# A change to a kernel

A Trainium2 kernel in raw Bass. Each change is traced through the code before it is run; then its result is given, and at the end why.

## The kernel

This version passes the check below. Lines that stand in the diff are not repeated here, as marked.

~~~python
from contextlib import ExitStack
import numpy as np
import concourse.bass as bass
from concourse import mybir
F32 = mybir.dt.float32
F32R = mybir.dt.float32r
I32 = mybir.dt.int32
ALU = mybir.AluOpType
ACT = mybir.ActivationFunctionType
TABLES = 26
FEATURES = TABLES + 1
# ... lines 12 to 27 stand in the diff
        for g in range(SLOTS):
            for i in range(PAIR_PARTS):
                c = 4 * i + k
                if g >= FEATURES or c >= COLUMNS:
                    yield 32 * k + g, i, None, False
                elif c + 1 <= g <= c + 13:
                    yield 32 * k + g, i, (c, g), False
                elif c + COLUMNS < FEATURES and g != c + COLUMNS:
                    yield 32 * k + g, i, (min(g, c + COLUMNS), max(g, c + COLUMNS)), True
                else:
                    yield 32 * k + g, i, None, False
def pieces():
    whole = [(n * BLOCK, BLOCK) for n in range(7)]
    return whole + [(7 * BLOCK, UNIT), (7 * BLOCK + UNIT, UNIT)]
PIECES = pieces()
def pieces_through(sample):
    return sum(first + count <= sample for first, count in PIECES)
def units_of(turns):
    return [at for at in turns if isinstance(at, int)]
def rests_of(turns):
    return [int(at[1:]) for at in turns if isinstance(at, str)]
def dlrm_program(nc, ids, gathered_tables, hot_ids, hot_tables, dense, w_dense, w_pairs, w2, columns, late_rows, y):
    batch, dim = dense.shape
    P = 128
    tiles, units, blocks = batch // P, batch // UNIT, batch // BLOCK
    tile_blocks, quads = P // BLOCK, BLOCK // 4
    hidden1, hidden2 = w_pairs.shape[2], w2.shape[1]
# ... lines 55 to 63 stand in the diff
        def psum(name, shape):
# ... lines 65 to 74 stand in the diff
        pairs = sbuf("pairs", [P, 2, 2, PAIR_PARTS, P])
        late_sb = sbuf("late_sb", [P, PAIR_PARTS], I32)
        w_pairs_sb = sbuf("w_pairs_sb", [P, PAIR_PARTS, hidden1])
        w_dense_sb = sbuf("w_dense_sb", [P, 2, hidden1])
        w_dense_sum = sbuf("w_dense_sum", [P, hidden1])
        w2_sb = sbuf("w2_sb", [P, n1, hidden2])
        columns_sb = sbuf("columns_sb", [P, n1 + n2 + n2])
        b1_sb, b2_sb, w3_sb = columns_sb[:, 0:n1], columns_sb[:, n1:n1 + n2], columns_sb[:, n1 + n2:n1 + 2 * n2]
        hidden1_t = sbuf("hidden1_t", [P, n1, P])
# ... lines 84 to 94 stand in the diff
        rest_ps = psum("rest_ps", [P, 512])
        gram_ps = psum("gram_ps", [P, 2, quads, SLOTS])
        layer1_ps = psum("layer1_ps", [P, 512])
        layer2_ps = psum("layer2_ps", [P, 2, 512])
        ids_in, dense_in, rows_found = sem("ids_in"), sem("dense_in"), sem("rows_found")
        hot_in = [sem(f"hot_in{n}") for n in range(n_hot)]
        weights_in = sem("weights_in")
        w_dense_summed, start_zeroed = sem("w_dense_summed"), sem("start_zeroed")
        ident_zeroed, ident_made, row_ids_made = sem("ident_zeroed"), sem("ident_made"), sem("row_ids_made")
        hi_made, hi_banked, lo_made, distance_made = sem("hi_made"), sem("hi_banked"), sem("lo_made"), sem("distance_made")
        one_hot_dve, one_hot_act = sem("one_hot_dve"), sem("one_hot_act")
# ... lines 106 to 112 stand in the diff
        gram_done, pairs_act, pairs_dve, folded = sem("gram_done"), sem("pairs_act"), sem("pairs_dve"), sem("folded")
        layer1_done, layer1_out = sem("layer1_done"), sem("layer1_out")
        layer2_done, layer2_out, layer2_out_dve = sem("layer2_done"), sem("layer2_out"), sem("layer2_out_dve")
        layer3_done, y_out, y_stored = sem("layer3_done"), sem("y_out"), sem("y_stored")
        n_weight_loads = 5
        slots = features_t[:, :, :].rearrange("p b s -> p s b")
        first_gathered = 1 + n_hot
        first_rest = first_gathered + TOGETHER * GROUPS
        def ring_at(n):
            return n % RING * BLOCK
        def unit_columns(u):
            at = ring_at(u // 2) + u % 2 * UNIT
            return features_t[:, at:at + UNIT, first_gathered:first_rest]
        def turned_unit(u):
            return turn_ps[:, u % 2, :].rearrange("p (b s) -> p b s", s=TOGETHER * GROUPS)
        def pair_block(n, j, k):
            count = len(range(k, COLUMNS, 4))
            first, size = PIECES[n]
            b, nq = first % P + j, size // 4
            src = gram_ps[32 * j:32 * j + FEATURES, n % 2, 0:nq, 0:2 * COLUMNS].rearrange("p q (h c) -> p q h c", h=2)
# ... lines 133 to 141 stand in the diff
        last_layer1_at = [layer1_ps[:, 0:P], turn_ps[:, 0, 0:P], turn_ps[:, 1, 0:P], rest_ps[:, 0:P]]
        last_layer2_at = [layer2_ps[:, 1, 0:P], gram_ps[:, 0, 0:4, :].rearrange("p q c -> p (q c)")]
        last_layer3_at = gram_ps[0:1, 1, 0:4, :].rearrange("p q c -> p (q c)")
        y_line = y.rearrange("(o b) c -> o (b c)", o=1)
        with nc.Block() as block:
            @block.sync
            def _(sp):
                sp.dma_start(ids_sb[:, :, :], ids).then_inc(ids_in, 16)
# ... lines 150 to 158 stand in the diff
                for t in range(tiles - 2):
                    sp.wait_ge(y_out, t + 1)
                    sp.dma_start(y_line[:, t * P:(t + 1) * P], y_row[0:1, t * P:(t + 1) * P]).then_inc(y_stored, 16)
                sp.wait_ge(y_out, tiles)
                sp.dma_start(y_line[:, (tiles - 2) * P:], y_row[0:1, (tiles - 2) * P:]).then_inc(y_stored, 16)
                sp.wait_ge(y_stored, 16 * (tiles - 1))
# ... lines 165 to 189 stand in the diff
                def place_unit(u):
                    if u // 2 >= RING:
                        act.wait_ge(gram_done, u // 2 - RING + 1)
                    act.wait_ge(turned, u + 1)
                    act.copy(unit_columns(u), turned_unit(u)).then_inc(placed, 1)
                def one_hot_part(i):
                    n, c = hot_list[i]
                    at = act_share.index(i)
# ... lines 198 to 204 stand in the diff
                    nc.scalar.activation(one_hot[:, i % ring, :], distance[:, at % 2, :], ACT.Relu, scale=-1.0,
                                         bias=1.0).then_inc(one_hot_act, 1)
# ... lines 207 to 233 stand in the diff
                        act.wait_ge(dense_turned, 1)
                        nc.scalar.activation(whole_t[:, 0, :], turn_ps[:, 0, :], ACT.Copy).then_inc(dense_copied, 1)
                    if n >= 1:
                        copy_whole(n - 1)
                    if n + 2 < n_hot:
                        high_part(n + 2)
                    for u in units_of(TURN_EARLY.get(n - 1, ())):
                        place_unit(u)
                copy_whole(n_hot - 1)
                act.wait_ge(weights_in, 16 * n_weight_loads)
                def pairs_of_act(n):
                    act.wait_ge(gram_done, n + 1)
                    for j in (0, 1):
                        for k in range(4):
                            last = act.copy(*pair_block(n, j, k))
                    last.then_inc(pairs_act, 1)
                def layer1_relu(t, at):
                    for m in range(n1):
                        if t < tiles - 1:
                            act.wait_ge(layer1_done, (t + 1) * n1)
                        else:
                            act.wait_ge(layer1_done, t * n1 + m + 1)
                        nc.scalar.activation(hidden1_t[:, m, :], at[m], ACT.Relu, bias=b1_sb[:, m:m + 1]).then_inc(layer1_out, 1)
                def layer2_relu(t, at, parts=range(n2)):
                    act.wait_ge(layer2_done, t + 1)
                    for m in parts:
                        nc.scalar.activation(hidden2_t[:, t % 2, m, :], at[m], ACT.Relu, bias=b2_sb[:, m:m + 1]).then_inc(layer2_out, 1)
                def results(t, at):
# ... lines 262 to 268 stand in the diff
                place_unit(7)
                pairs_of_act(3)
                place_unit(8)
                layer1_relu(0, layer1_at)
                place_unit(9)
                pairs_of_act(4)
                layer2_relu(0, layer2_at)
                place_unit(10)
                results(0, layer3_at)
                layer1_relu(1, layer1_at)
                place_unit(11)
                pairs_of_act(5)
                layer2_relu(1, layer2_at)
                results(1, layer3_at)
                place_unit(12)
                place_unit(13)
                pairs_of_act(6)
                layer1_relu(2, layer1_at)
                place_unit(14)
                layer2_relu(2, layer2_at)
                results(2, layer3_at)
                pairs_of_act(7)
                place_unit(15)
                pairs_of_act(8)
                layer1_relu(tiles - 1, last_layer1_at)
                layer2_relu(tiles - 1, last_layer2_at, range(n2 - 1))
                results(tiles - 1, last_layer3_at)
# ... lines 296 to 306 stand in the diff
                        dve.wait_ge(gram_done, n - RING + 1)
                    at = ring_at(n)
                    nc.vector.tensor_copy(slots[:, 0:count, at:at + BLOCK],
                                          whole_t[:, 0:count, n * BLOCK:(n + 1) * BLOCK]).then_inc(whole_placed, 1)
# ... lines 311 to 327 stand in the diff
                        dve.wait_ge(hot_in[n], 32)
# ... lines 329 to 341 stand in the diff
                    place_whole(n)
                dve.wait_ge(weights_in, 16 * n_weight_loads)
                nc.vector.tensor_tensor(w_dense_sum[:, :], w_dense_sb[:, 0, :], w_dense_sb[:, 1, :], ALU.add).then_inc(w_dense_summed, 1)
                dve.wait_ge(whole_made, n_hot)
                def pairs_of_dve(n):
                    dve.wait_ge(gram_done, n + 1)
                    for j in (2, 3):
                        for k in range(4):
                            last = nc.vector.tensor_copy(*pair_block(n, j, k))
                    last.then_inc(pairs_dve, 1)
                def fold(n):
                    dve.wait_ge(pairs_act, n + 1)
                    dve.wait_ge(pairs_dve, n + 1)
                    first, size = PIECES[n]
                    b = first % P
                    both = pairs[:, first // P % 2, :, :, b:b + size]
                    late = late_sb[:, :].rearrange("p (i o) -> p i o", o=1).broadcast_to([P, PAIR_PARTS, size])
# ... lines 359 to 368 stand in the diff
                place_whole(5)
# ... lines 370 to 386 stand in the diff
                fold(8)
                dve.wait_ge(layer2_done, tiles)
                nc.vector.tensor_scalar(hidden2_t[:, (tiles - 1) % 2, n2 - 1, :], last_layer2_at[n2 - 1], b2_sb[:, n2 - 1:n2], 0.0,
                                        ALU.add, ALU.max).then_inc(layer2_out_dve, 1)
            @block.tensor
            def _(pe):
                def turn_unit(u):
                    if u >= 2:
                        pe.wait_ge(placed, u - 1)
                    pe.wait_ge(rows_in[u], 16 * GROUPS)
                    for m in range(GROUPS):
# ... lines 398 to 408 stand in the diff
                            turn_unit(at)
                        else:
                            turn_rest(int(at[1:]))
                def products(n):
                    first, size = PIECES[n]
                    of = first // BLOCK
                    pe.wait_ge(whole_placed, of + 1)
                    pe.wait_ge(last_placed, 1)
                    pe.wait_ge(placed, (first + size) // UNIT)
                    pe.wait_ge(rest_placed, of + 1)
                    if n < 2:
                        pe.wait_ge(whole_made, n_hot - 1 + n)
                    else:
                        pe.wait_ge(pairs_act, n - 1)
                        pe.wait_ge(pairs_dve, n - 1)
                    for q in range(size // 4):
                        for j in range(4):
                            b = ring_at(of) + first % BLOCK + q * 4 + j
                            last = nc.tensor.matmul(gram_ps[32 * j:32 * j + FEATURES, n % 2, q, 0:2 * COLUMNS],
                                                    features_t[:, b, 0:FEATURES],
                                                    features_t[:, b, 0:2 * COLUMNS], start=True, stop=True)
                    last.then_inc(gram_done, 1)
                def layer1_dense(t, m, at):
                    nc.tensor.matmul(at[m], w_dense_sum[:, m * P:(m + 1) * P], whole_t[:, 0, t * P:(t + 1) * P], start=True, stop=False)
                def layer1_pairs(t, m, at):
                    pe.wait_ge(folded, pieces_through((t + 1) * P))
                    for i in range(PAIR_PARTS):
                        last = nc.tensor.matmul(at[m], w_pairs_sb[:, i, m * P:(m + 1) * P], pairs[:, t % 2, 0, i, :],
                                                start=False, stop=(i == PAIR_PARTS - 1))
                    last.then_inc(layer1_done, 1)
                def layer1(t):
                    if t >= 1:
                        pe.wait_ge(layer1_out, t * n1)
                    for m in range(n1):
                        layer1_dense(t, m, layer1_at)
                        layer1_pairs(t, m, layer1_at)
                def layer2(t, at):
                    pe.wait_ge(layer1_out, (t + 1) * n1)
                    if t >= 1:
                        pe.wait_ge(y_out, t)
                    for m in range(n2):
                        for i in range(n1):
                            last = nc.tensor.matmul(at[m], w2_sb[:, i, m * P:(m + 1) * P],
                                                    hidden1_t[:, i, :], start=(i == 0), stop=(i == n1 - 1))
                    last.then_inc(layer2_done, 1)
                def layer3(t, at, of_act=n2):
                    pe.wait_ge(layer2_out, t * n2 + of_act)
                    for i in range(n2):
                        last = nc.tensor.matmul(at, w3_sb[:, i:i + 1], hidden2_t[:, t % 2, i, :], start=(i == 0), stop=(i == n2 - 1))
                    last.then_inc(layer3_done, 1)
# ... lines 459 to 466 stand in the diff
                        pe.wait_ge(one_hot_act, act_share.index(i) + 1)
                    else:
                        pe.wait_ge(one_hot_dve, i + 1 - len([a for a in act_share if a < i]))
# ... lines 470 to 514 stand in the diff
                products(7)
                turn_unit(15)
                products(8)
                pe.wait_ge(layer1_out, (tiles - 1) * n1)
                for m in range(n1):
                    layer1_dense(tiles - 1, m, last_layer1_at)
                for m in range(n1):
                    layer1_pairs(tiles - 1, m, last_layer1_at)
                for i in range(n1):
                    pe.wait_ge(layer1_out, (tiles - 1) * n1 + i + 1)
                    for m in range(n2):
                        last = nc.tensor.matmul(last_layer2_at[m], w2_sb[:, i, m * P:(m + 1) * P],
                                                hidden1_t[:, i, :], start=(i == 0), stop=(i == n1 - 1))
                last.then_inc(layer2_done, 1)
                pe.wait_ge(layer2_out_dve, 1)
                layer3(tiles - 1, last_layer3_at, of_act=n2 - 1)
def kernel(**inputs):
    import numpy as _np
    import concourse.bacc as _bacc
    from concourse import mybir as _mybir
    from concourse.bass_utils import run_bass_kernel_spmd as _run
    nc = _bacc.Bacc("TRN2", target_bir_lowering=False, num_devices=1)
    arrays = {}
    def give(name, a):
        a = _np.ascontiguousarray(a)
        arrays[f"in_{name}"] = a
        return nc.dram_tensor(f"in_{name}", a.shape, _mybir.dt.from_np(a.dtype), kind="ExternalInput").ap()
    w1 = _np.asarray(inputs["W_top1"])
    dim = inputs["r_dense_features"].shape[1]
    pair_row = {}
    for a in range(FEATURES):
        for b in range(a + 1, FEATURES):
            pair_row[a, b] = dim + len(pair_row)
    w_pairs = _np.zeros((128, PAIR_PARTS, w1.shape[1]), w1.dtype)
    late_rows = _np.zeros((128, PAIR_PARTS), _np.int32)
    for p, i, pair, late in pair_places():
        late_rows[p, i] = late
        if pair is not None:
            w_pairs[p, i] = w1[pair_row[tuple(sorted(FEATURE_OF[s] for s in pair))]]
    w_dense = _np.stack([w1[:dim], w1[dim + len(pair_row):]])
    columns = _np.concatenate([_np.asarray(inputs[n]).reshape(-1, 128).T for n in ("b_top1", "b_top2", "W_top3")], axis=1)
# ... lines 556 to 577 stand in the diff
        give("w2", inputs["W_top2"]),
        give("columns", columns),
        give("late_rows", late_rows),
    ]
    y = nc.dram_tensor("y", (inputs["ids"].shape[0], 1), _mybir.dt.float32, kind="ExternalOutput").ap()
    dlrm_program(nc, *args, y)
    r = _run(nc, [arrays], core_ids=[0])
    return r.results[0]["y"]
~~~

## The check

Each version is built for the chip and then run in the instruction-level simulator with its race detector on. The run must end, and the outputs must be finite and agree with the reference within bounds. A version can fail by a data race, a semaphore race, a deadlock, NaN or inf, wrong values, a read of memory that it has not written, or a refusal by the build. The simulator fills memory that was never written with NaN and refuses most reads of bytes that still belong to an earlier tile.

## Change 1, to the kernel above

~~~diff
--- before.py
+++ after.py
@@ -12,16 +12,16 @@
 SLOTS = 32
 COLUMNS = 14
 PAIR_PARTS = 4
-HOT = (1, 7, 13, 16, 19, 21, 23, 25)
-HOT_PARTS = 8
+HOT = (1, 7, 13, 16, 19, 21, 23, 25, 0)
+HOT_PARTS = (8, 8, 8, 8, 8, 8, 8, 8, 10)
 GATHERED = tuple(i for i in range(TABLES) if i not in HOT)
 UNIT, BLOCK = 32, 64
 TOGETHER = 4
 GROUPS = len(GATHERED) // TOGETHER
 REST = len(GATHERED) - TOGETHER * GROUPS
-GATHERS = 2 * GROUPS + 1
+GATHERS = 4 * GROUPS + 1
 RING = 3
-TURN_EARLY = {1: ("r0", 0), 2: (1, "r1"), 3: (2,), 5: (3, "r2"), 6: (4,)}
+TURN_EARLY = {1: ("r0", 0), 2: (1,), 3: (2,), 4: (3, "r1"), 6: (4,), 7: (5,)}
 FEATURE_OF = (0, *(1 + i for i in HOT), *(1 + i for i in GATHERED))
 def pair_places():
     for k in range(4):
@@ -55,9 +55,10 @@
     n1, n2 = hidden1 // P, hidden2 // P
     n_hot = len(HOT)
     ring, table_ring = 8, 4
-    hot_list = [(n, c) for n in range(n_hot) for c in range(HOT_PARTS)]
+    hot_list = [(n, c) for n in range(n_hot) for c in range(HOT_PARTS[n])]
+    max_parts = max(HOT_PARTS)
     act_share = [i for i, (n, c) in enumerate(hot_list) if c == 5]
-    assert GROUPS == 4 and REST * BLOCK == P and hidden1 == 512 and 1 + n_hot + len(GATHERED) == FEATURES
+    assert GROUPS == 4 and REST == 1 and hidden1 == 512 and 1 + n_hot + len(GATHERED) == FEATURES
     with ExitStack() as ctx:
         def sbuf(name, shape, dt=F32):
             return ctx.enter_context(nc.sbuf_tensor(name, shape, dt))
@@ -65,10 +66,10 @@
             return ctx.enter_context(nc.psum_tensor(name, shape, F32))
         def sem(name):
             return ctx.enter_context(nc.semaphore(name))
-        ids_sb = sbuf("ids_sb", [P, blocks + 1, GATHERS], I32)
-        row_at = sbuf("row_at", [P, blocks, GATHERS], I32)
+        ids_sb = sbuf("ids_sb", [P, tiles + 1, GATHERS], I32)
+        row_at = sbuf("row_at", [P, tiles, GATHERS], I32)
         rows = sbuf("rows", [P, units, GROUPS, dim])
-        rest_rows = sbuf("rest_rows", [P, blocks, dim])
+        rest_rows = sbuf("rest_rows", [P, tiles, dim])
         dense_rows = sbuf("dense_rows", [P, tiles, dim])
         whole_t = sbuf("whole_t", [P, 1 + n_hot, batch])
         features_t = sbuf("features_t", [P, RING * BLOCK, SLOTS])
@@ -84,11 +85,11 @@
         hidden2_t = sbuf("hidden2_t", [P, 2, n2, P])
         y_row = sbuf("y_row", [1, batch])
         ident = sbuf("ident", [P, P])
-        row_ids = sbuf("row_ids", [P, HOT_PARTS])
+        row_ids = sbuf("row_ids", [P, 2, max_parts])
         hot_ids_sb = sbuf("hot_ids_sb", [P, n_hot, batch], I32)
-        table_sb = sbuf("table_sb", [P, table_ring, HOT_PARTS * dim])
-        table_hi = sbuf("table_hi", [P, 3, HOT_PARTS * dim], F32R)
-        table_lo = sbuf("table_lo", [P, 3, HOT_PARTS * dim], F32R)
+        table_sb = sbuf("table_sb", [P, table_ring, max_parts * dim])
+        table_hi = sbuf("table_hi", [P, 3, max_parts * dim], F32R)
+        table_lo = sbuf("table_lo", [P, 3, max_parts * dim], F32R)
         distance = sbuf("distance", [P, 2, batch])
         one_hot = sbuf("one_hot", [P, ring, batch], F32R)
         turn_ps = psum("turn_ps", [P, 2, 512])
@@ -106,7 +107,7 @@
         one_hot_used, whole_made = sem("one_hot_used"), sem("whole_made")
         dense_turned, dense_copied = sem("dense_turned"), sem("dense_copied")
         rows_in = [sem(f"rows_in{u}") for u in range(units)]
-        rest_in = [sem(f"rest_in{n}") for n in range(blocks)]
+        rest_in = [sem(f"rest_in{t}") for t in range(tiles)]
         turned, placed = sem("turned"), sem("placed")
         rest_turned, rest_placed = sem("rest_turned"), sem("rest_placed")
         whole_placed, last_placed = sem("whole_placed"), sem("last_placed")
@@ -133,9 +134,18 @@
             src = src[:, :, :, k:k + 4 * (count - 1) + 1:4].rearrange("p q h i -> p h i q")
             return pairs[32 * k:32 * k + FEATURES, first // P % 2, :, 0:count, b:b + 4 * (nq - 1) + 1:4], src
         def hot_bank(n):
-            return gram_ps[:, n % 2, :, :].rearrange("p q c -> p (q c)")
-        half_banks = [layer1_ps[:, :], layer2_ps[:, 0, :], layer2_ps[:, 1, :]]
-        half = HOT_PARTS * dim // 2
+            return gram_ps[:, (n + n_hot) % 2, :, :].rearrange("p q c -> p (q c)")
+        banks = [layer1_ps[:, :], layer2_ps[:, 0, :], layer2_ps[:, 1, :]]
+        banked = [(n, c, min(c + 4, HOT_PARTS[n])) for n in range(n_hot) for c in range(0, HOT_PARTS[n], 4)]
+        def columns_of(c, end):
+            return slice(c * dim, end * dim)
+        def banked_before(n):
+            return len([at for at in banked if at[0] < n])
+        def used_through(n):
+            return sum(HOT_PARTS[:n + 1])
+        def row_id(n, c):
+            kind = sorted(set(HOT_PARTS)).index(HOT_PARTS[n])
+            return row_ids[:, kind, c:c + 1]
         layer1_at = [layer1_ps[:, m * P:(m + 1) * P] for m in range(n1)]
         layer2_at = [layer2_ps[:, 0, m * P:(m + 1) * P] for m in range(n2)]
         layer3_at = layer2_ps[0:1, 0, n2 * P:(n2 + 1) * P]
@@ -150,9 +160,9 @@
                 for n in range(n_hot):
                     sp.dma_start(hot_ids_sb[:, n, :], hot_ids[n:n + 1, :].broadcast_to([P, batch])).then_inc(hot_in[n], 16)
                     if n >= table_ring:
-                        sp.wait_ge(lo_made, 2 * (n - table_ring + 1))
+                        sp.wait_ge(lo_made, banked_before(n - table_ring + 1))
                     if n > 0:
-                        sp.dma_start(table_sb[:, n % table_ring, :], hot_tables[:, n, :]).then_inc(hot_in[n], 16)
+                        sp.dma_start(table_sb[:, n % table_ring, 0:HOT_PARTS[n] * dim], hot_tables[n]).then_inc(hot_in[n], 16)
                 sp.dma_start(w_dense_sb[:, :, :], w_dense.rearrange("c p n -> p c n")).then_inc(weights_in, 16)
                 sp.dma_start(w_pairs_sb[:, :, :], w_pairs).then_inc(weights_in, 16)
                 sp.dma_start(w2_sb[:, :, :], w2.rearrange("(c p) n -> p c n", p=P)).then_inc(weights_in, 16)
@@ -165,25 +175,26 @@
             @block.gpsimd
             def _(pool):
                 nc.gpsimd.memset(ident[:, :], 0.0).then_inc(ident_zeroed, 1)
-                nc.gpsimd.iota(row_ids[:, :], pattern=[[1, HOT_PARTS]], base=0, channel_multiplier=HOT_PARTS,
-                               allow_small_or_imprecise_dtypes=True).then_inc(row_ids_made, 1)
+                for kind, parts in enumerate(sorted(set(HOT_PARTS))):
+                    nc.gpsimd.iota(row_ids[:, kind, 0:parts], pattern=[[1, parts]], base=0, channel_multiplier=parts,
+                                   allow_small_or_imprecise_dtypes=True).then_inc(row_ids_made, 1)
                 pool.wait_ge(ident_zeroed, 1)
                 nc.gpsimd.affine_select(out=ident[:, :], in_=ident[:, :], compare_op=ALU.not_equal, fill=1.0,
                                         base=0, pattern=[[-1, P]], channel_multiplier=1).then_inc(ident_made, 1)
                 pool.wait_ge(rows_found, 1)
-                for n in range(blocks):
-                    pool.indirect_dma_start(rest_rows[:, n, :], None, gathered_tables,
-                                            bass.IndirectOffsetOnAxis(ap=row_at[:, n, GATHERS - 1:GATHERS], axis=0)
-                                            ).then_inc(rest_in[n], 16)
-                    for h in range(2):
+                for t in range(tiles):
+                    pool.indirect_dma_start(rest_rows[:, t, :], None, gathered_tables,
+                                            bass.IndirectOffsetOnAxis(ap=row_at[:, t, GATHERS - 1:GATHERS], axis=0)
+                                            ).then_inc(rest_in[t], 16)
+                    for h in range(4):
                         for m in range(GROUPS):
                             at = h * GROUPS + m
-                            pool.indirect_dma_start(rows[:, 2 * n + h, m, :], None, gathered_tables,
-                                                    bass.IndirectOffsetOnAxis(ap=row_at[:, n, at:at + 1], axis=0)
-                                                    ).then_inc(rows_in[2 * n + h], 16)
+                            pool.indirect_dma_start(rows[:, 4 * t + h, m, :], None, gathered_tables,
+                                                    bass.IndirectOffsetOnAxis(ap=row_at[:, t, at:at + 1], axis=0)
+                                                    ).then_inc(rows_in[4 * t + h], 16)
             @block.scalar
             def _(act):
-                act.dma_start(table_sb[:, 0, :], hot_tables[:, 0, :]).then_inc(hot_in[0], 16)
+                act.dma_start(table_sb[:, 0, 0:HOT_PARTS[0] * dim], hot_tables[0]).then_inc(hot_in[0], 16)
                 act.dma_start(dense_rows[:, :, :], dense.rearrange("(t p) d -> p t d", p=P)).then_inc(dense_in, 16)
                 act.dma_start(columns_sb[:, :], columns).then_inc(weights_in, 16)
                 act.dma_start(late_sb[:, :], late_rows).then_inc(weights_in, 16)
@@ -198,7 +209,7 @@
                     if at >= 2:
                         act.wait_ge(one_hot_act, at - 1)
                     nc.scalar.activation(distance[:, at % 2, :], hot_ids_sb[:, n, :], ACT.Abs, scale=-1.0,
-                                         bias=row_ids[:, c:c + 1]).then_inc(distance_made, 1)
+                                         bias=row_id(n, c)).then_inc(distance_made, 1)
                     if i >= ring:
                         act.wait_ge(one_hot_used, i - ring + 1)
                     act.wait_ge(distance_made, at + 1)
@@ -207,27 +218,31 @@
                 def high_part(n):
                     act.wait_ge(hot_in[n], 32)
                     if n >= 3:
-                        act.wait_ge(one_hot_used, HOT_PARTS * (n - 2))
-                    for h in range(2):
-                        own = slice(h * half, (h + 1) * half)
+                        act.wait_ge(one_hot_used, used_through(n - 3))
+                    made = banked_before(n + 1)
+                    if n > 0:
+                        own = columns_of(0, HOT_PARTS[n])
+                        nc.scalar.activation(table_hi[:, n % 3, own], table_sb[:, n % table_ring, own],
+                                             ACT.Copy).then_inc(hi_made, made - banked_before(n))
+                    for at, (of, c, end) in enumerate(banked):
+                        if of != n:
+                            continue
+                        own = columns_of(c, end)
                         if n == 0:
                             nc.scalar.activation(table_hi[:, n % 3, own], table_sb[:, n % table_ring, own], ACT.Copy).then_inc(hi_made, 1)
-                        elif h == 0:
-                            nc.scalar.activation(table_hi[:, n % 3, :], table_sb[:, n % table_ring, :], ACT.Copy).then_inc(hi_made, 2)
-                        at = 2 * n + h
                         if at >= 3:
                             act.wait_ge(lo_made, at - 2)
-                        act.wait_ge(hi_made, at + 1)
-                        nc.scalar.activation(half_banks[at % 3], table_hi[:, n % 3, own].bitcast(F32), ACT.Copy).then_inc(hi_banked, 1)
+                        act.wait_ge(hi_made, at + 1 if n == 0 else made)
+                        nc.scalar.activation(banks[at % 3][:, 0:(end - c) * dim], table_hi[:, n % 3, own].bitcast(F32), ACT.Copy).then_inc(hi_banked, 1)
                 def copy_whole(n):
-                    act.wait_ge(one_hot_used, HOT_PARTS * (n + 1))
+                    act.wait_ge(one_hot_used, used_through(n))
                     if n == n_hot - 1:
                         act.wait_ge(start_zeroed, 1)
                         act.copy(features_t[:, 0:RING * BLOCK, n + 1], hot_bank(n)[:, 0:RING * BLOCK]).then_inc(last_placed, 1)
                     nc.scalar.activation(whole_t[:, n + 1, :], hot_bank(n), ACT.Copy).then_inc(whole_made, 1)
                 high_part(0)
                 high_part(1)
-                act.wait_ge(row_ids_made, 1)
+                act.wait_ge(row_ids_made, len(set(HOT_PARTS)))
                 for n in range(n_hot):
                     one_hot_part(act_share[n])
                     if n == 1:
@@ -262,7 +277,6 @@
                     act.wait_ge(layer3_done, t + 1)
                     nc.scalar.activation(y_row[0:1, t * P:(t + 1) * P], at, ACT.Copy).then_inc(y_out, 1)
                 pairs_of_act(0)
-                place_unit(5)
                 pairs_of_act(1)
                 place_unit(6)
                 pairs_of_act(2)
@@ -296,11 +310,11 @@
             @block.vector
             def _(dve):
                 dve.wait_ge(ids_in, 16)
-                starts = ids_sb[:, blocks:, :].broadcast_to([P, blocks, GATHERS])
-                nc.vector.tensor_tensor(row_at[:, :, :], ids_sb[:, 0:blocks, :], starts, ALU.add).then_inc(rows_found, 1)
+                starts = ids_sb[:, tiles:, :].broadcast_to([P, tiles, GATHERS])
+                nc.vector.tensor_tensor(row_at[:, :, :], ids_sb[:, 0:tiles, :], starts, ALU.add).then_inc(rows_found, 1)
                 nc.vector.memset(features_t[:, :, FEATURES:SLOTS], 0.0).then_inc(start_zeroed, 1)
                 nc.vector.memset(pairs[:, :, :, :, :], 0.0).then_inc(start_zeroed, 1)
-                dve.wait_ge(row_ids_made, 1)
+                dve.wait_ge(row_ids_made, len(set(HOT_PARTS)))
                 def place_whole(n):
                     count = n_hot if n < RING else 1 + n_hot
                     if n >= RING:
@@ -311,17 +325,18 @@
                 def place_rest(n):
                     if n >= RING:
                         dve.wait_ge(gram_done, n - RING + 1)
-                    dve.wait_ge(rest_turned, n + 1)
-                    at = ring_at(n)
-                    nc.vector.tensor_copy(slots[:, first_rest:FEATURES, at:at + BLOCK],
-                                          rest_ps[:, 0:P].rearrange("p (s b) -> p s b", b=BLOCK)).then_inc(rest_placed, 1)
+                    dve.wait_ge(rest_turned, n // tile_blocks + 1)
+                    at, v = ring_at(n), n % tile_blocks
+                    nc.vector.tensor_copy(features_t[:, at:at + BLOCK, first_rest],
+                                          rest_ps[:, v * BLOCK:(v + 1) * BLOCK]).then_inc(rest_placed, 1)
                 def low_part(n):
-                    for h in range(2):
-                        own = slice(h * half, (h + 1) * half)
-                        at = 2 * n + h
+                    for at, (of, c, end) in enumerate(banked):
+                        if of != n:
+                            continue
+                        own = columns_of(c, end)
                         dve.wait_ge(hi_banked, at + 1)
                         nc.vector.tensor_tensor(table_lo[:, n % 3, own], table_sb[:, n % table_ring, own],
-                                                half_banks[at % 3], ALU.subtract).then_inc(lo_made, 1)
+                                                banks[at % 3][:, 0:(end - c) * dim], ALU.subtract).then_inc(lo_made, 1)
                 low_part(0)
                 for i, (n, c) in enumerate(hot_list):
                     if c == 0:
@@ -329,13 +344,14 @@
                     if i not in act_share:
                         if i >= ring:
                             dve.wait_ge(one_hot_used, i - ring + 1)
-                        nc.vector.tensor_scalar(one_hot[:, i % ring, :], hot_ids_sb[:, n, :], row_ids[:, c:c + 1],
+                        nc.vector.tensor_scalar(one_hot[:, i % ring, :], hot_ids_sb[:, n, :], row_id(n, c),
                                                 None, ALU.is_equal).then_inc(one_hot_dve, 1)
                     if c == 1 and n + 1 < n_hot:
                         low_part(n + 1)
                     if c == 4:
                         for r in rests_of(TURN_EARLY.get(n - 1, ())):
-                            place_rest(r)
+                            for of in range(2 * r, min(2 * r + 2, RING)):
+                                place_rest(of)
                 dve.wait_ge(dense_copied, 1)
                 dve.wait_ge(whole_made, n_hot - 1)
                 for n in range(RING):
@@ -359,10 +375,10 @@
                     nc.vector.copy_predicated(both[:, 0], late, both[:, 1]).then_inc(folded, 1)
                 pairs_of_dve(0)
                 fold(0)
+                place_rest(3)
                 place_whole(3)
                 pairs_of_dve(1)
                 fold(1)
-                place_rest(3)
                 place_whole(4)
                 pairs_of_dve(2)
                 fold(2)
@@ -370,17 +386,17 @@
                 pairs_of_dve(3)
                 fold(3)
                 place_rest(4)
+                place_rest(5)
                 place_whole(6)
                 pairs_of_dve(4)
                 fold(4)
-                place_rest(5)
                 place_whole(7)
                 pairs_of_dve(5)
                 fold(5)
                 place_rest(6)
+                place_rest(7)
                 pairs_of_dve(6)
                 fold(6)
-                place_rest(7)
                 pairs_of_dve(7)
                 fold(7)
                 pairs_of_dve(8)
@@ -398,11 +414,11 @@
                         out = turned_unit(u)[:, :, m * TOGETHER:(m + 1) * TOGETHER].rearrange("p b s -> p s b")
                         last = nc.tensor.transpose(out, rows[:, u, m, :], ident[:, :])
                     last.then_inc(turned, 1)
-                def turn_rest(n):
-                    if n >= 1:
-                        pe.wait_ge(rest_placed, n)
-                    pe.wait_ge(rest_in[n], 16)
-                    nc.tensor.transpose(rest_ps[:, 0:P], rest_rows[:, n, :], ident[:, :]).then_inc(rest_turned, 1)
+                def turn_rest(t):
+                    if t >= 1:
+                        pe.wait_ge(rest_placed, tile_blocks * t)
+                    pe.wait_ge(rest_in[t], 16)
+                    nc.tensor.transpose(rest_ps[:, 0:P], rest_rows[:, t, :], ident[:, :]).then_inc(rest_turned, 1)
                 def turn(turns):
                     for at in turns:
                         if isinstance(at, int):
@@ -459,8 +475,8 @@
                 for i, (n, c) in enumerate(hot_list):
                     if c == 0 and n >= 2:
                         pe.wait_ge(whole_made, n - 1)
-                    if c % (HOT_PARTS // 2) == 0:
-                        at = 2 * n + c // (HOT_PARTS // 2)
+                    if c % 4 == 0:
+                        at = banked_before(n) + c // 4
                         pe.wait_ge(hi_made, at + 1)
                         pe.wait_ge(lo_made, at + 1)
                     if i in act_share:
@@ -470,45 +486,41 @@
                     nc.tensor.matmul(hot_bank(n), table_hi[:, n % 3, c * dim:(c + 1) * dim],
                                      one_hot[:, i % ring, :], start=(c == 0), stop=False)
                     nc.tensor.matmul(hot_bank(n), table_lo[:, n % 3, c * dim:(c + 1) * dim],
-                                     one_hot[:, i % ring, :], start=False, stop=(c == HOT_PARTS - 1)).then_inc(one_hot_used, 1)
-                    if c == HOT_PARTS - 1 and n == 0:
+                                     one_hot[:, i % ring, :], start=False, stop=(c == HOT_PARTS[n] - 1)).then_inc(one_hot_used, 1)
+                    if c == HOT_PARTS[n] - 1 and n == 0:
                         pe.wait_ge(ident_made, 1)
                         pe.wait_ge(dense_in, 16)
                         for t in range(tiles):
                             last = nc.tensor.transpose(turn_ps[:, 0, t * P:(t + 1) * P], dense_rows[:, t, :], ident[:, :])
                         last.then_inc(dense_turned, 1)
-                    if c == HOT_PARTS - 1 and n in TURN_EARLY:
+                    if c == HOT_PARTS[n] - 1 and n in TURN_EARLY:
                         pe.wait_ge(dense_copied, 1)
                         turn(TURN_EARLY[n])
                 products(0)
-                turn_unit(5)
                 products(1)
-                turn_rest(3)
                 turn_unit(6)
                 products(2)
                 turn_unit(7)
                 products(3)
-                turn_rest(4)
+                turn_rest(2)
                 turn_unit(8)
                 pe.wait_ge(w_dense_summed, 1)
                 layer1(0)
                 turn_unit(9)
                 products(4)
                 layer2(0, layer2_at)
-                turn_rest(5)
                 turn_unit(10)
                 layer3(0, layer3_at)
                 layer1(1)
                 turn_unit(11)
                 products(5)
                 layer2(1, layer2_at)
-                turn_rest(6)
+                turn_rest(3)
                 layer3(1, layer3_at)
                 turn_unit(12)
                 turn_unit(13)
                 products(6)
                 layer1(2)
-                turn_rest(7)
                 turn_unit(14)
                 layer2(2, layer2_at)
                 layer3(2, layer3_at)
@@ -556,22 +568,23 @@
     tables = [_np.asarray(inputs[f"tbl_{i}"]) for i in range(TABLES)]
     ids = _np.asarray(inputs["ids"])
     four = TOGETHER * GROUPS
-    by_unit = ids[:, list(GATHERED[:four])].reshape(-1, 2, UNIT, GROUPS, TOGETHER).transpose(4, 2, 0, 1, 3).reshape(128, -1, 2 * GROUPS)
-    by_block = ids[:, list(GATHERED[four:])].reshape(-1, BLOCK, REST).transpose(2, 1, 0).reshape(128, -1, 1)
+    by_unit = ids[:, list(GATHERED[:four])].reshape(-1, 4, UNIT, GROUPS, TOGETHER).transpose(4, 2, 0, 1, 3).reshape(128, -1, 4 * GROUPS)
+    by_tile = ids[:, GATHERED[four]].reshape(-1, 128).T[:, :, None]
     starts = _np.cumsum([0] + [tables[i].shape[0] for i in GATHERED])[:-1].astype(_np.int32)
-    unit_starts = _np.repeat(starts[:four].reshape(GROUPS, TOGETHER).T, UNIT, axis=0)
-    block_starts = _np.repeat(starts[four:], BLOCK)[:, None]
-    table_starts = _np.concatenate([unit_starts, unit_starts, block_starts], axis=1)
-    gather_ids = _np.concatenate([by_unit, by_block], axis=2)
-    hot_tables = _np.zeros((len(HOT), 128 * HOT_PARTS, dim), w1.dtype)
-    for n, i in enumerate(HOT):
-        hot_tables[n, :tables[i].shape[0]] = tables[i]
-    hot_tables = hot_tables.reshape(len(HOT), 128, -1).transpose(1, 0, 2)
+    unit_starts = _np.tile(_np.repeat(starts[:four].reshape(GROUPS, TOGETHER).T, UNIT, axis=0), 4)
+    tile_starts = _np.full((128, 1), starts[four])
+    table_starts = _np.concatenate([unit_starts, tile_starts], axis=1)
+    gather_ids = _np.concatenate([by_unit, by_tile], axis=2)
+    hot_tables = []
+    for i, parts in zip(HOT, HOT_PARTS):
+        padded = _np.zeros((128 * parts, dim), w1.dtype)
+        padded[:tables[i].shape[0]] = tables[i]
+        hot_tables.append(padded.reshape(128, parts * dim))
     args = [
         give("ids", _np.concatenate([gather_ids, table_starts[:, None]], axis=1)),
         give("gathered_tables", _np.concatenate([tables[i] for i in GATHERED])),
         give("hot_ids", ids.T[list(HOT)]),
-        give("hot_tables", hot_tables),
+        [give(f"tbl_{i}", table) for i, table in zip(HOT, hot_tables)],
         give("dense", inputs["r_dense_features"]),
         give("w_dense", w_dense),
         give("w_pairs", w_pairs),
~~~

### Trace

1. Hunks in order.
- Constants: `HOT` gains table 0 and `HOT_PARTS` becomes a tuple (eight 8s and a 10). `GATHERS` and `TURN_EARLY` change.
- `hot_list`, `max_parts` and the `REST == 1` assert change.
- `ids_sb`, `row_at`, `rest_rows` and `rest_in` go per tile. `row_ids`, `table_sb`, `table_hi` and `table_lo` are resized.
- `hot_bank` changes parity. `banks`, `banked` and the counting helpers replace the halves.
- SP, Pool, ACT and DVE use the new counts. `place_unit(5)` moves into the ACT loop.
- `turn_rest` goes per tile, and `place_rest` and `turn_rest` change places in the schedules.
- The host packs ids per tile and passes one DRAM tensor per hot table.

2. Shapes. There are 9 hot and 17 gathered tables, so `GROUPS` = 4, `REST` = 1 and `GATHERS` = 17. With `GATHERS` = 4*4+1, columns 0..15 are h*4+m and 16 is the rest. The nine products pieces and unit 15 give batch 512: 16 units, 8 blocks, 4 tiles. `first_gathered` = 10 and `first_rest` = 26 = `FEATURES` - 1. Slots are dense 0, hot 1..9, gathered 10..25, rest 26, and `FEATURE_OF` has the same order. This adds up.

3. Is there SBUF space? Taking dim 128, hidden1 512, hidden2 256, bytes per partition are:
- 340 + 272 + 32768 rows + 2048 rest + 2048 dense + 20480 whole + 24576 features = 82532.
- pairs 8192, late 16, w_pairs 8192, w_dense 4096, sum 2048, w2 4096, columns 32, hidden1 2048, hidden2 2048, y 2048, ident 512, row_ids 80 bring 115940.
- hot ids 18432, table_sb 20480, hi and lo 30720, distance 4096, one_hot 16384 bring 206052.

The Trainium skill's SBUF page gives about 208 KiB, 212992 bytes, usable. That leaves about 6.8 KiB. PSUM allocations are unchanged, and there are fewer semaphores (rest_in loses 4, hot_in gains 1).

4. Host layout. `reshape(-1, 4, UNIT, GROUPS, TOGETHER).transpose(4, 2, 0, 1, 3)` gives partition s*32+b, tile, column h*4+m. Pool reads `at = h * GROUPS + m` into unit 4t+h. `unit_starts` is [128,4] tiled to [128,16], the same column order. `by_tile` puts sample t*128+p on partition p, and `starts[16]` exists. The concatenation is [128, 5, 17], equal to `ids_sb`. Each `rows_in` gets four increments of 16, the 64 awaited.

5. Hot rows. A table is reshaped to (128, parts*dim), so partition p holds rows p*parts+c. The iota has `channel_multiplier=parts` in kind 0 (8) or 1 (10), and `row_id` selects that kind. Columns 8 and 9 of kind 0 are never written. Are they read? c stays below `HOT_PARTS[n]`, so no. Both readers wait for `row_ids_made` 2, one per iota. Table 0's row count is not printed; the padding needs at most 1280.

6. Pieces. `banked` has 16 pieces for tables 0..7 and pieces 16, 17, 18 (512, 512, 256 columns) for table 8. `high_part(0)` raises `hi_made` once per piece. Later calls raise it by 2, the last by 3, reaching 19. PE at n=8 uses `at` = 16 + c//4 for c = 0, 4, 8, so waits up to 19. Each piece fits one bank of 512 fp32.

7. Bank reuse. ACT waits `lo_made` >= at-2 before writing `banks[at % 3]`, so piece at-3 has been subtracted. Does the third piece deadlock? `high_part(8)` runs at ACT n=6 and needs `lo_made` 14, 15, 16. Those come from `low_part(7)` at DVE n=6, c=1. It needs `hi_banked` 16 from ACT n=5, and DVE's slot there needs `one_hot_used` 42, inside table 5, whose ACT one-hot is issued before `high_part(7)`. No cycle. Start: piece 3 needs `lo_made` 1 from `low_part(0)`, which precedes the DVE loop.

8. Table buffers. Table 8's DMA takes slot 0 after `lo_made` 10, table 4's last piece. Its `hi_banked` wait also orders ACT's reads. `table_hi[:, 2]` is rewritten after `used_through(5)` = 48. `table_lo` follows through `hi_banked`.

9. `hot_bank`: table 0 in bank 1, table 7 in bank 0, table 8 in bank 1. PE begins table n after `whole_made` n-1, so the same-parity predecessor is copied. `products(0)` writes bank 0 after `whole_made` 8 (tables 0..7), `products(1)` bank 1 after 9. ACT's read of table 8 may coincide only with PE in bank 0, a different bank. `place_whole(0..2)` copies slots 0..8 after 8 copies; slot 9 comes from `last_placed`.

10. Early turns. PE turns unit 0 after table 1, 1 after 2, 2 after 3, 3 after 4, 4 after 6, 5 after 7. ACT places them at n = 2, 3, 4, 5, 7, 8. PE waits: unit 2 needs placed 1, unit 3 needs 2, unit 4 needs 3, unit 5 needs 4. All are placed in an earlier trip. At ACT n=8 the one-hot 69 is issued before `place_unit(5)`, and needs `one_hot_used` 62, whose ACT one-hot 61 came at n=7. No circular wait. Unit 5 is block 2 and overwrites nothing in the ring.

11. Rest transposes. r0 follows PE table 1; DVE places blocks 0 and 1 at n=2. r1 follows table 4 and waits `rest_placed` 2; DVE places only block 2 at n=5, since `min(4, RING)` is 3. Block 3 comes after `fold(0)`, with `gram_done` 1 satisfied. Could `rest_ps` be overwritten before block 3 is read? `turn_rest(2)` waits `rest_placed` 4, which closes it. `turn_rest(3)` waits 6. Column slices are v*64 for v = n % 2, right for a transpose of sample columns. Each [P, 64] copy reads one PSUM input and writes a stride-32 SBUF view, legal on VectorE.

12. Late schedule. `products(3)` needs rest 4 and whole 4, both after `fold(0)`. `turn_rest(2)` follows it; DVE places 4 and 5 after `fold(3)`, with `gram_done` 3 met. `products(4)` needs rest 5. `products(5)` needs rest 6. `layer1(1)` needs folded 4, done before those placements. `turn_rest(3)` follows `layer2(1)`; DVE places 6 and 7 after `fold(5)`, needing `gram_done` 5 at most. `products(6)` needs rest 7, placed by then, and `whole_placed` 7. `products(7)` needs rest 8. Ends without a cycle.

13. Other bank owners. Piece 18 sits in `layer1_ps`; PE waited for `lo_made` 19 before `layer1(0)`, so both ACT's write and DVE's read are finished. `rest_ps` serves the last layer 1 only after `rest_placed` 8. Both turn banks are free after `products(8)` waits placed 16. The dense transpose completes and `dense_copied` is awaited before unit 0.

14. Weighing. No race, cycle, wrong index or unwritten read was found. What remains is the unprinted size of table 0 and moderate SBUF slack. The riskiest new access is `turn_rest` rewriting `rest_ps` while a second block is unplaced; `pe.wait_ge(rest_placed, tile_blocks * t)` closes it. The forecast is a pass.

Verdict before the run: it passes the check (chance of passing: 88 in 100).

### Result

The version passed the check. It also gave the right result on a Trainium2 chip.

## Why change 1 passed

A near version failed with a data race:

~~~text
PsumBankConflict: PSUM bank conflict (core 0): PE WRITE(gram_ps) and the earlier Activation READ(gram_ps) both use PSUM bank 3, partitions 0-31, and nothing orders them: the earlier instruction is Activation instruction #68 and engine PE is only synchronized with Activation instructions through #67.
Prior Instruction I-460 : ACT Activation out=[dt.float32@whole_t_set+4608:[[5120, 128], [1, 512]]] in=[dt.float32@gram_ps_set:[[1024, 128], [1, 512]], 0, 1, 0] func=ActivationFunctionType.Copy  update:S[whole_made]++1
[cut]
~~~

From that version to this one:

~~~diff
--- before.py
+++ after.py
@@ -135,5 +135,5 @@
             return pairs[32 * k:32 * k + FEATURES, first // P % 2, :, 0:count, b:b + 4 * (nq - 1) + 1:4], src
         def hot_bank(n):
-            return gram_ps[:, n % 2, :, :].rearrange("p q c -> p (q c)")
+            return gram_ps[:, (n + n_hot) % 2, :, :].rearrange("p q c -> p (q c)")
         banks = [layer1_ps[:, :], layer2_ps[:, 0, :], layer2_ps[:, 1, :]]
         banked = [(n, c, min(c + 4, HOT_PARTS[n])) for n in range(n_hot) for c in range(0, HOT_PARTS[n], 4)]
~~~

The tight place is the hand-over of `gram_ps` from the hot tables to the pair products. `products(0)` writes gram index 0 and, for `n < 2`, waits only `whole_made` >= `n_hot - 1 + n`. That is 8, the copies of tables 0 to 7. It also waits `last_placed` 1, but the ACT copy that raises it is issued before the `whole_t` copy of table 8. Table 8 must therefore lie in the other bank.

`(n + n_hot) % 2` ensures this. With `n_hot` 9, table 8 gives 17 % 2 = 1 and table 7 gives 16 % 2 = 0. `products(1)`, which writes index 1, waits `whole_made` 9.

With `n % 2`, the odd table count put table 8 in index 0. The message names that read: `whole_t_set+4608` is 9 * 512, slot 9, table 8. It lies in PSUM bank 3, which is index 0 after the two banks of `turn_ps` and the one of `rest_ps`. PE was synchronized through Activation #67 and the read is #68. The PE write is likely the first matmul of `products(0)`, since the message gives only its tensor.

The waits come from the code; the message states the conflict. The Trainium skill's PSUM page says two engines on one bank and quadrant at once raise a hardware error. The near version was not run on a chip.

The trace in hindsight. The forecast was right. Step 9 decided it: table 8 in bank 1, `products(0)` in bank 0 after `whole_made` 8, `products(1)` after 9. Step 14 ranked `turn_rest` and `rest_ps` as riskiest, while the near run broke at the `gram_ps` hand-over that step 9 had closed.

Step 7 is false in one place: of `lo_made` 14, 15, 16 it says "Those come from `low_part(7)`". Value 14 comes from piece 13 in `low_part(6)`; `low_part(7)` raises it to 15 and 16. The absence of a cycle stands.

Step 5 left table 0's row count open; the result settles that it fits the 1280 padded rows. The build settles that the buffers fit in SBUF; the total of 206052 bytes still rests on the sizes that step 3 assumed.

To carry over. When a change alters how many items alternate between two PSUM banks, recompute which bank the last item ends in, and check that the next user of that bank waits for the last item's read and not only for the one before it.
